# A change to a kernel

A Trainium2 kernel in raw Bass. Each change is traced through the code before it is run; then its result is given, and at the end why.

## The inputs

The reference program's inputs, by name, type and shape:

~~~text
dense_ctx: float32 [512, 16]
ids: int32 [512, 32]
tbl_0: float32 [1250, 32]
tbl_1: float32 [125000, 32]
tbl_2: float32 [125000, 32]
tbl_3: float32 [125000, 32]
tbl_4: float32 [12500, 32]
tbl_5: float32 [12500, 32]
tbl_6: float32 [1250, 32]
tbl_7: float32 [1250, 32]
tbl_8: float32 [125000, 32]
tbl_9: float32 [12500, 32]
tbl_10: float32 [12500, 32]
tbl_11: float32 [125000, 32]
tbl_12: float32 [12500, 32]
tbl_13: float32 [1000, 32]
tbl_14: float32 [125000, 32]
tbl_15: float32 [1000, 32]
tbl_16: float32 [12500, 32]
tbl_17: float32 [125000, 32]
tbl_18: float32 [1000, 32]
tbl_19: float32 [12500, 32]
tbl_20: float32 [1000, 32]
tbl_21: float32 [1000, 32]
tbl_22: float32 [1000, 32]
tbl_23: float32 [1000, 32]
tbl_24: float32 [1250, 32]
tbl_25: float32 [1000, 32]
tbl_26: float32 [1250, 32]
tbl_27: float32 [1000, 32]
tbl_28: float32 [1000, 32]
tbl_29: float32 [1000, 32]
tbl_30: float32 [1250, 32]
tbl_31: float32 [1250, 32]
W_top1: float32 [272, 512]
b_top1: float32 [512]
W_top2: float32 [512, 256]
b_top2: float32 [256]
W_top3: float32 [256, 1]
L0_rec_filter_0: float32 [1, 1024, 128]
L0_rec_filter_1: float32 [1, 4096, 128]
~~~

## The kernel

This version passes the check below. Parts that the changes do not touch are left out, as marked.

~~~python
from contextlib import ExitStack
import numpy as np
import concourse.bass as bass
from concourse import mybir
F32 = mybir.dt.float32
F32R = mybir.dt.float32r
I32 = mybir.dt.int32
U32 = mybir.dt.uint32
ALU = mybir.AluOpType
ACT = mybir.ActivationFunctionType
AX = mybir.AxisListType
B, F, D, N, DENSE = 512, 32, 32, 128, 16
TOP1, TOP2 = 512, 256
STACK = 64 + DENSE + 1
TOP_LOADS = 6
P = 128
BT = P // D
GB = 16
DT = P // GB
TILES = B // BT
TG = 4
GROUPS = TILES // TG
COLS = TG * P
KP = 5
SH = P // F
BANK = 512
HB = BANK // N
NK = F // HB
RING = 6
SLOTS = 3
BUFS = 3
LASTK = KP - 1
WHOLE = 1
SPLIT = KP - WHOLE
UNSPLIT = 2
WARM_UP = 32
FIRST_ROWS = SLOTS * TG
PICKS = {"first": 0, 0: 1, 1: 2, 2: 3, 3: 4, 4: 5}
PICK_ORDER = (4, 0, 1, 2, 3)
W1_LOADS = 4
ACT_BANKS = ((0, 1, 3, 5, 6),) * TG
PARTNER = {2: 0, 4: 1, 7: 5}
DVE_BANKS = (tuple(PARTNER),) * TG
SCALED = HB * len(ACT_BANKS[0])
FOLD = 6
FOLD_LAST = (6, 6, 6, 6)
HALVES = 2
def signals(banks, g, u, k):
    if k < 0:
        g, u, k = (g, u - 1, k + NK) if u else (g.plus(-1), TG - 1, k + NK)
    return g.times(sum(map(len, banks)), sum(map(len, banks[:u])) + sum(x <= k for x in banks[u]))
class Group:
    def __init__(self, i, r):
        self.i, self.r = (i if 0 <= r < SLOTS else i + r // SLOTS), r % SLOTS
    def plus(self, n):
        return Group(self.i, self.r + n)
    def times(self, k, add=0):
        return self.i * (SLOTS * k) + (self.r * k + add)
    def uses(self, k):
        return self.i * k + k
def wait(engine, semaphore, value):
    if not isinstance(value, int) or value > 0:
        engine.wait_ge(semaphore, value)
def over_groups(engine, body):
    body(Group(0, 0), 0)
    body(Group(0, 1), 1)
    loops = (GROUPS - 2) // SLOTS - 1
    with engine.Fori(0, loops) as i:
        for r in range(2, 2 + SLOTS):
            body(Group(i, r), None)
    for g in range(2 + SLOTS * loops, GROUPS):
        body(Group(g // SLOTS, g % SLOTS), g)
LAST = Group((GROUPS - 1) // SLOTS, (GROUPS - 1) % SLOTS)
def tower(nc, ids_and_bounds, copy_of, ones_of_b, picks, table, dense_x, dense_w, w0a, w0b, w1, wt1, wt2, bt2, wt3, y):
    ctx = ExitStack()
    with ctx:
        def sb(name, shape, dt=F32):
            return ctx.enter_context(nc.sbuf_tensor(name, shape, dt))
        def sem(name):
            return ctx.enter_context(nc.semaphore(name))
        h1_rows = nc.dram_tensor("h1_scratch", [N, B], F32, kind="Internal").ap()
        et = nc.dram_tensor("et_scratch", [2 * F, B * D], F32, kind="Internal").ap()
# ... lines 83 to 106 left out
        csum = sb("csum", [P, SLOTS, N, TG])
# ... lines 108 to 119 left out
        h1 = sb("h1", [P, B])
        c1_end = sb("c1_end", [P, TG, N])
# ... lines 122 to 127 left out
        bt2_sb = sb("bt2_sb", [P, TOP2 // P])
        wt3_sb = sb("wt3_sb", [P, TOP2 // P])
        ones_sb = sb("ones_sb", [P, 1])
        y_sb = sb("y_sb", [1, B])
# ... lines 132 to 137 left out
        a2 = second[:, 0:2, :]
        base_late, a1_late = (second[:, 4, n * P:(n + 1) * P].rearrange("p (j b) -> p j b", b=2 * GB) for n in (0, 1))
        a2_first, a2_sum = (second[:, n, 0:GB * (GROUPS - 2)] for n in (2, 3))
# ... lines 141 to 144 left out
        ps_y = ctx.enter_context(nc.psum_tensor("ps_y", [P, RING, BANK], F32))
        ps_c = ctx.enter_context(nc.psum_tensor("ps_c", [P, COLS], F32))
        ps_h1 = ctx.enter_context(nc.psum_tensor("ps_h1", [P, B], F32))
# ... lines 148 to 184 left out
        first_c_hi = sem("first_c_hi")
        first_c_lo = sem("first_c_lo")
        h0_done = sem("h0_done")
        y_ready = sem("y_ready")
        act_scaled = sem("act_scaled")
        dve_scaled = sem("dve_scaled")
        folded = sem("folded")
        reduced = sem("reduced")
        parts_rectified = sem("parts_rectified")
        c1_ready = sem("c1_ready")
        h1_done = sem("h1_done")
        end_rectified = sem("end_rectified")
        h1_ready = sem("h1_ready")
        c1_turned_ready = sem("c1_turned_ready")
        h1_summed = sem("h1_summed")
        h1_written = [sem(f"h1_written{s}") for s in range(SLOTS)]
        h1_in = sem("h1_in")
        early_h1_hi = sem("early_h1_hi")
        stacked_rest = sem("stacked_rest")
        h1_lo_ready = sem("h1_lo_ready")
        last_h1_lo = sem("last_h1_lo")
        top_hi_ready = sem("top_hi_ready")
        top_lo_ready = sem("top_lo_ready")
        a1_hi_ready = sem("a1_hi_ready")
        a1_lo_ready = sem("a1_lo_ready")
        mm_top = sem("mm_top")
        act_top = sem("act_top")
        dve_top = sem("dve_top")
        a2_weighted = sem("a2_weighted")
        base_kept = sem("base_kept")
        a1_added = sem("a1_added")
        ones_ready = sem("ones_ready")
        y_out = sem("y_out")
        block = ctx.enter_context(nc.Block())
        def buffer_of(g, u):
            return (TG * g.r + u) % BUFS
        def unsplit(g):
            return isinstance(g.i, int) and g.times(1) < UNSPLIT
        def splits_at_once(g):
            return SPLIT if unsplit(g) else 1
        def by_tile(x):
            return x.rearrange("p (b o d) -> p o b d", b=GB, d=DT)
        def before(g, u, n=1):
            return (g, u - n) if u >= n else (g.plus(-1), u + TG - n)
        def fields_folded(g, u):
            return FOLD_LAST[u] if isinstance(g.i, int) and g.times(1) == GROUPS - 1 else FOLD
        def place_of(u, k):
            return HB * ACT_BANKS[u].index(k)
        def bank_of(g, u, k):
            return (NK * (TG * g.r + u) + k) % RING
        free = [ps_y[:, bank_of(LAST, TG - 1, k), :] for k in range(NK - RING, NK)]
        ps_a2, ps_out, ps_out_late = free[0:2], free[3], ps_c[:, :]
        ps_a1_late = ps_c[:, 0:TOP1 // P * 2 * GB].rearrange("p (j b) -> p j b", b=2 * GB)
        ps_a2_late = [bank[:, 0:2 * GB] for bank in (ps_h1, free[2])]
        FIRST_TILE, OTHER_TILES = slice(0, P), slice(P, COLS)
        early, late, last_rows = slice(0, GB * (GROUPS - 2)), slice(GB * (GROUPS - 2), B), slice(GB * (GROUPS - 1), B)
        @block.sync
        def _(sp):
            sp.dma_start(ids_and_bounds_sb[:, :], ids_and_bounds).then_inc(ids_in, 16)
            def filters(n):
                fields = slice(n * F // W1_LOADS, (n + 1) * F // W1_LOADS)
                sp.dma_start(w1_raw[:, fields, :], w1[:, fields, :]).then_inc(w1_in[n], 16)
            sp.dma_start(w0a_sb, w0a).then_inc(w0_in, 16)
            sp.dma_start(w0b_sb, w0b).then_inc(w0_in, 16)
            sp.dma_start(copy_sb[:, :], copy_of).then_inc(w0_in, 16)
            sp.dma_start(picks_sb[:, :, :], picks).then_inc(picks_in, 16)
            filters(0)
            for s in range(SLOTS):
                sp.sem_inc(h1_written[s], 16 * BT)
# ... lines 254 to 256 left out
            def stage(g):
                sp.dma_start(rows_now[:, g.r, :], rows[:, bass.ds(g.times(TG), TG)]).then_inc(rows_staged, 16)
            def send(g, following=False):
                cols = g.times(COLS)
                sp.wait_ge(gathered[g.r], g.uses(16 * TG))
                sp.sem_inc(sp_passed, 1)
                if following:
                    stage(g.plus(1))
                for copy in range(2):
                    here = et[copy * F:(copy + 1) * F, bass.ds(cols, COLS)].rearrange("f (b c) -> b f c", b=BT)
                    sp.dma_start(here, gat[:, g.r, :]).then_inc(et_written, 16)
            def fetch(g):
# ... lines 269 to 276 left out
                def shifted(rows_on, step):
                    return bass.AP(tensor=lead.tensor, offset=lead.offset + rows_on * row,
                                   ap=[[row, F], [step, SH], [1, COLS]])
                sp.dma_start(first[:, :], shifted(0, 0)).then_inc(pairs_in[0], 16)
                for k in range(KP):
                    sp.dma_start(second[:, k, :], shifted(SH * k, row if k < LASTK else 0)).then_inc(pairs_in[k], 16)
            send(Group(0, 1))
            filters(W1_LOADS - 1)
# ... lines 285 to 292 left out
            sp.dma_start(wt2_sb[:, :, :], wt2.rearrange("(k p) n -> p k n", p=P)).then_inc(top_in, 16)
            sp.dma_start(wt3_sb[:, :], wt3).then_inc(top_in, 16)
            sp.dma_start(bt2_sb[:, :], bt2).then_inc(top_in, 16)
            sp.dma_start(dense_x_sb[:, :], dense_x).then_inc(top_in, 16)
            def write_h1(g):
                sp.wait_ge(h1_summed, g.times(1, 1))
                sp.sem_inc(sp_passed, 1)
                for j in range(BT):
                    lead = h1_rows[D * j:D * j + 1, bass.ds(g.times(GB), GB)]
                    there = bass.AP(tensor=lead.tensor, offset=lead.offset, ap=[[BT, BT], [B, D], [1, BT]])
                    sp.dma_start(there, h1_sums[:, g.r, BT * j:BT * (j + 1)]).then_inc(h1_written[g.r], 16)
            def body(g, number):
                if number is None or number > 1:
                    write_h1(g.plus(-2))
                if number is None or number + SLOTS < GROUPS:
                    send(g.plus(SLOTS), number is None or number + SLOTS + 1 < GROUPS)
                    fetch(g.plus(SLOTS))
            over_groups(sp, body)
            for s in range(SLOTS):
                sp.wait_ge(h1_written[s], 16 * BT * (len(range(s, GROUPS - 2, SLOTS)) + 1))
            sp.dma_start(h1[:, early], h1_rows[:, early]).then_inc(h1_in, 16)
            sp.wait_ge(act_top, 3)
            sp.wait_ge(dve_top, 5)
            sp.dma_start(y, y_sb[:, :]).then_inc(y_out, 16)
            sp.wait_ge(y_out, 16)
        @block.gpsimd
        def _(pool):
            def gather(g, tiles):
                if 0 in tiles:
                    pool.wait_ge(es_ready, g.times(1, 1 - SLOTS))
                    wait(pool, et_written, g.times(32, -32 * SLOTS))
                    pool.wait_ge(rows_staged, g.times(16, 16 * (1 - SLOTS)))
                    pool.sem_inc(pool_passed, 1)
                for u in tiles:
                    pool.indirect_dma_start(
                        out=gat[:, g.r, u * D:(u + 1) * D], out_offset=None, in_=table,
                        in_offset=bass.IndirectOffsetOnAxis(ap=rows_now[:, g.r, u:u + 1], axis=0),
                    ).then_inc(gathered[g.r], 16)
            def split_z(g, k):
                pool.wait_ge(z_hi_ready, g.times(SPLIT, k + 1 - WHOLE))
                wait(pool, l0_done, g.times(1))
                nc.gpsimd.tensor_tensor(z_lo[:, k, :], z[:, k, :], z_hi[:, k, :].bitcast(F32),
                                        ALU.subtract).then_inc(z_lo_ready, splits_at_once(g))
            def multiply(g, k):
                pool.wait_ge(pairs_in[k], g.times(32 if k == 0 else 16))
                if k < WHOLE or (isinstance(g.i, int) and g.times(1) <= UNSPLIT):
                    wait(pool, l0_done, g.times(1))
                else:
                    wait(pool, z_lo_ready, g.times(SPLIT, k + 1 - KP))
                nc.gpsimd.tensor_tensor(z[:, k, :], first[:, :], second[:, k, :], ALU.mult).then_inc(z_ready, 1)
            def fold(g, u):
                count = fields_folded(g, u)
                folded_banks = ACT_BANKS[u][:(2 * count - 1) // HB + 1]
                pool.wait_ge(act_scaled, signals(ACT_BANKS, g, u, folded_banks[-1]))
                pool.wait_ge(dve_scaled, signals(DVE_BANKS, g, u, max(k for k in DVE_BANKS[u] if PARTNER[k] in folded_banks)))
                buf = buffer_of(g, u)
                low, high = prod[:, buf, 0:count // 2, :, :], prod[:, buf, count // 2:count, :, :]
                nc.gpsimd.tensor_tensor(high, high, low, ALU.add).then_inc(folded, 1)
            def stack_rest(rounded, whole, at):
                nc.gpsimd.tensor_tensor(rounded[at, :], whole[at, :], rounded[at, :].bitcast(F32),
                                        ALU.subtract).then_inc(stacked_rest, 1)
# ... lines 354 to 366 left out
            Z_AT_FIRST = {0: ((1, 0), (1, 1), (1, 2)), 1: ((1, 3), (1, 4)), 3: ((2, 0),)}
            Z_LO_AT_FIRST = {2: (4,)}
            Z_AT = {0: ((1, 1), (1, 2), (1, 3)), 1: ((1, 4),), 3: ((2, 0),)}
            Z_LO_AT = {1: (1, 2), 2: (3, 4)}
            def body(g, number):
                more = number is None or number + 1 < GROUPS
                gathered_at = {2: range(TG)} if number == 0 else {2: (0,), 3: (1, 2, 3)}
                for u in range(TG):
# ... lines 375 to 383 left out
                    if (number, u) == (GROUPS - 1, 0):
                        pool.wait_ge(top_hi_ready, 4)
                        pool.wait_ge(folded, LAST.times(TG))
                        stack_rest(dense_x_r, dense_x_sb, slice(32, 32 + DENSE))
                        pool.wait_ge(stacked_rest, 1)
                        stack_rest(dense_w_r, dense_w_sb, slice(64, STACK))
                        pool.wait_ge(stacked_rest, 2)
                    if (number, u) == (GROUPS - 1, 1):
# ... lines 392 to 397 left out
                        pool.wait_ge(l0_done, GROUPS)
                        nc.gpsimd.tensor_copy(h1_hi[:, early], h1[:, early]).then_inc(early_h1_hi, 1)
                        pool.wait_ge(early_h1_hi, 1)
                        nc.gpsimd.tensor_tensor(h1_lo[:, early], h1[:, early], h1_hi[:, early].bitcast(F32),
# ... lines 402 to 421 left out
        def _(act):
            def split_z(g, k):
                act.wait_ge(z_ready, g.times(KP, k + 1))
                wait(act, l0_done, g.times(1))
                nc.scalar.activation(z_hi[:, k, :], z[:, k, :], ACT.Copy,
                                     scale=copy_sb[:, 0:1] if k == LASTK else 1.0).then_inc(z_hi_ready, splits_at_once(g))
            def round_z(tiles, hi_ready, count):
                nc.scalar.activation(by_tile(z_hi[:, LASTK, :])[:, tiles], by_tile(z[:, LASTK, :])[:, tiles], ACT.Copy,
                                     scale=copy_sb[:, 0:1]).then_inc(hi_ready, count)
            def rectify_first(at, out_of, hi_ready):
                nc.scalar.activation(c_hi[:, 0, at], out_of[:, at], ACT.Relu).then_inc(hi_ready, 1)
            def rectify_hi(g):
                act.wait_ge(l0_done, g.times(1, 1))
                if not isinstance(g.i, int) or g.i > 0:
                    act.wait_ge(h0_done, g.times(1, 1 - SLOTS))
                nc.scalar.activation(c_hi[:, g.r, :], ps_c[:, :], ACT.Relu).then_inc(c_hi_ready, 1)
            def rectify_parts(g):
                act.wait_ge(reduced, g.times(TG * HALVES, TG * HALVES))
                wait(act, c1_ready, g.times(1))
                nc.scalar.activation(c1_parts[:, :, :], csum[:, g.r, :, :], ACT.Relu).then_inc(parts_rectified, 1)
            def rectify_end(u):
                act.wait_ge(reduced, LAST.times(TG * HALVES, (u + 1) * HALVES))
                nc.scalar.activation(c1_end[:, u, :], csum[:, LAST.r, :, u], ACT.Relu).then_inc(end_rectified, 1)
            def scale(g, u, k):
                if k == ACT_BANKS[u][0]:
                    if u == 0:
                        act.wait_ge(es_ready, g.times(1, 1))
                    wait(act, reduced, g.times(TG * HALVES, (u + 1 - BUFS) * HALVES))
                act.wait_ge(y_ready, g.times(TG * NK, u * NK + k + 1))
                for j in range(HB):
                    h, place = HB * k + j, place_of(u, k) + j
                    last = nc.scalar.activation(prod[:, buffer_of(g, u), place // 2, :, place % 2],
                                                ps_y[:, bank_of(g, u, k), j * N:(j + 1) * N], ACT.Copy,
                                                scale=es[:, g.r, u, h:h + 1])
                last.then_inc(act_scaled, 1)
            def round_w1(banks):
                for k in banks:
                    act.wait_ge(w1_in[k * W1_LOADS // NK], 16)
                    nc.scalar.activation(w1_hi[:, k * HB:(k + 1) * HB, :], w1_raw[:, k * HB:(k + 1) * HB, :],
                                         ACT.Copy).then_inc(w1_hi_ready, 1)
            act.wait_ge(picks_in, 16)
            nc.scalar.activation(picks_r[:, :, :], picks_sb[:, :, :], ACT.Copy).then_inc(picks_ready, 1)
            round_w1((0, 1))
            act.wait_ge(spread_zeroed, 2)
            act.wait_ge(gathered[0], 16 * TG)
            for q in range(BT):
                at = slice(q * F, (q + 1) * F)
                nc.scalar.activation(spread_hi[at, q * P:(q + 1) * P], gat[at, 0, :], ACT.Copy).then_inc(spread_hi_ready, 1)
            act.wait_ge(picked, 1)
            nc.scalar.activation(first_picked, ps_y[:, PICKS["first"], :], ACT.Copy).then_inc(first_copied, 1)
            act.wait_ge(w0_in, 48)
            act.wait_ge(first_z, 1)
            round_z(slice(0, 1), first_z_hi, 1)
            round_w1((2, 3))
            act.wait_ge(l0_first, 1)
            rectify_first(FIRST_TILE, ps_h1, first_c_hi)
            round_w1((4, 5))
            def body(g, number):
                more = number is None or number + 1 < GROUPS
                for u in range(TG):
                    for k in range(NK):
                        if number == 0 and (u, k) == (0, 3):
                            act.wait_ge(z_ready, KP)
                            round_z(slice(1, TG), z_hi_ready, SPLIT)
                            round_w1((6, 7))
                        if number == 0 and (u, k) == (0, 5):
                            act.wait_ge(l0_done, 1)
                            rectify_first(OTHER_TILES, ps_c, c_hi_ready)
                        if number == GROUPS - 1 and (u, k) in A1_HI_AT:
                            rectify_a1(A1_HI_AT.index((u, k)))
                        if k in ACT_BANKS[u]:
                            scale(g, u, k)
                        for (n, chunk), at in (Z_HI_AT_FIRST if number == 0 else Z_HI_AT).items():
                            if at == (u, k) and (number is None or number + n < GROUPS):
                                split_z(g.plus(n), chunk)
                        if (u, k) == (1, 6) and number != 0:
                            rectify_parts(g.plus(-1))
                        if number == GROUPS - 1 and (u, k) in ((2, 7), (3, 5)):
                            rectify_end(u - 2)
                        if more and (u, k) == (3, 1):
                            rectify_hi(g.plus(1))
            Z_HI_AT_FIRST = {(1, 4): (2, 1)}
            Z_HI_AT = {(1, 1): (0, 3), (1, 2): (0, 5), (1, 3): (1, 0), (1, 4): (1, 5)}
            A1_HI_AT = ((2, 1), (2, 5), (3, 1), (3, 5))
            def rectify_a1(j):
                act.wait_ge(mm_top, j + 1)
                nc.scalar.activation(base_late[:, j, :], ps_c[:, late], ACT.Copy).then_inc(base_kept, 1)
                nc.scalar.activation(a1_hi[j][:, early], ps_c[:, early], ACT.Relu).then_inc(a1_hi_ready, 1)
            over_groups(act, body)
            rectify_end(2)
            act.wait_ge(mm_top, 5)
            nc.scalar.activation(a2[:, 0, early], ps_a2[0][:, early], ACT.Relu, bias=bt2_sb[:, 0:1]).then_inc(act_top, 1)
            act.wait_ge(act_top, 1)
            nc.scalar.activation(a2_first, a2[:, 0, early], ACT.Copy, scale=wt3_sb[:, 0:1]).then_inc(a2_weighted, 1)
            rectify_end(3)
            act.wait_ge(h1_done, 2)
            nc.scalar.activation(h1[:, late], ps_h1[:, late], ACT.Copy).then_inc(h1_ready, 1)
            act.wait_ge(mm_top, 8)
            nc.scalar.activation(y_sb[:, early], ps_out[0:1, early], ACT.Copy).then_inc(act_top, 1)
            act.wait_ge(mm_top, 9)
            nc.scalar.activation(a2[:, 0, late], ps_a2_late[0], ACT.Relu, bias=bt2_sb[:, 0:1]).then_inc(act_top, 1)
        @block.vector
        def _(dve):
            nc.vector.memset(warm.bitcast(F32), 0.0).then_inc(warm_zeroed, 1)
            nc.vector.memset(spread_hi.bitcast(F32), 0.0).then_inc(spread_zeroed, 1)
            nc.vector.memset(spread_lo.bitcast(F32), 0.0).then_inc(spread_zeroed, 1)
            nc.vector.memset(ones_sb[:, :], 1.0).then_inc(ones_ready, 1)
            nc.vector.memset(rows[:, TILES:TILES + TG], 0).then_inc(rows_past, 1)
            dve.wait_ge(ids_in, 16)
            for part, at in ((slice(0, FIRST_ROWS), 0), (slice(FIRST_ROWS, TILES), 4)):
                nc.vector.tensor_copy(idf[:, part], ids_sb[:, part]).then_inc(rows_step, 1)
                dve.wait_ge(rows_step, at + 1)
                nc.vector.tensor_scalar(neg[:, part], idf[:, part], 0.0, bounds_sb[:, 1:2], ALU.is_lt,
                                        ALU.mult).then_inc(rows_step, 1)
                dve.wait_ge(rows_step, at + 2)
                nc.vector.scalar_tensor_tensor(out=neg[:, part], in0=idf[:, part], scalar=bounds_sb[:, 2:3], in1=neg[:, part],
                                               op0=ALU.add, op1=ALU.add).then_inc(rows_step, 1)
                dve.wait_ge(rows_step, at + 3)
                nc.vector.tensor_scalar(rows[:, part], neg[:, part], bounds_sb[:, 2:3], bounds_sb[:, 0:1], ALU.max,
                                        ALU.min).then_inc(rows_step, 1)
            dve.wait_ge(w0_in, 48)
            nc.vector.tensor_tensor(w0_sum[:, :, :], w0a_sb, w0b_sb, ALU.add).then_inc(w0_step, 1)
            dve.wait_ge(w0_step, 1)
            nc.vector.tensor_copy(w0_hi[:, :, :], w0_sum[:, :, :]).then_inc(w0_step, 1)
# ... lines 546 to 548 left out
            nc.vector.scalar_tensor_tensor(out=w0_lo[:, LASTK, :], in0=w0_hi[:, LASTK, :].bitcast(F32), scalar=copy_sb[:, 1:2],
                                           in1=w0_sum[:, LASTK, :], op0=ALU.mult, op1=ALU.add).then_inc(w_ready, 1)
            def turn(g):
                dve.wait_ge(gathered[g.r], g.uses(16 * TG))
                nc.vector.transpose(es[:, g.r, :, :], gat[:, g.r, :].rearrange("p (u o d) -> p o u d", u=TG, d=DT)).then_inc(es_ready, 1)
            def multiply_picked(k, tiles, done):
                out, rows_of_first, rows_of_second = (by_tile(x)[:, tiles] for x in (z[:, k, :], first_picked, ps_y[:, PICKS[k], :]))
                nc.vector.tensor_tensor(out, rows_of_first, rows_of_second, ALU.mult).then_inc(done, 1)
            def multiply_others(k):
                multiply_picked(k, slice(1, TG), z_ready)
            def rest_z(tiles, lo_ready, count):
                low, whole, high = (by_tile(x[:, LASTK, :])[:, tiles] for x in (z_lo, z, z_hi))
                nc.vector.tensor_tensor(low, whole, high.bitcast(F32), ALU.subtract).then_inc(lo_ready, count)
            def rest_first(at, out_of, hi_ready, lo_ready):
                dve.wait_ge(hi_ready, 1)
                nc.vector.scalar_tensor_tensor(out=c_lo[:, 0, at], in0=out_of[:, at], scalar=0.0, in1=c_hi[:, 0, at].bitcast(F32),
                                               op0=ALU.max, op1=ALU.subtract).then_inc(lo_ready, 1)
            def rest_c(g):
                dve.wait_ge(c_hi_ready, g.times(1, 1))
                nc.vector.scalar_tensor_tensor(out=c_lo[:, g.r, :], in0=ps_c[:, :], scalar=0.0, in1=c_hi[:, g.r, :].bitcast(F32),
                                               op0=ALU.max, op1=ALU.subtract).then_inc(c_lo_ready, 1)
            def sum_h0(g):
                dve.wait_ge(c_lo_ready, g.times(1, 1))
                nc.vector.tensor_reduce(
                    h0[:, bass.ds(g.times(GB), GB)],
                    c_both[:, g.r, :].bitcast(F32).rearrange("p (o b d) -> p b o d", b=GB, d=DT),
                    AX.XY, ALU.add).then_inc(h0_done, 1)
            def scale(g, u, k):
                if k == DVE_BANKS[u][0]:
# ... lines 578 to 581 left out
                for j in range(HB):
                    h, place = HB * k + j, place_of(u, PARTNER[k]) + j
                    summed = prod[:, buffer_of(g, u), place // 2, :, place % 2]
                    last = nc.vector.scalar_tensor_tensor(out=summed, in0=ps_y[:, bank_of(g, u, k), j * N:(j + 1) * N],
                                                          scalar=es[:, g.r, u, h:h + 1], in1=summed,
                                                          op0=ALU.mult, op1=ALU.add)
                last.then_inc(dve_scaled, 1)
            def reduce(g, u, half):
                if half == 0:
                    dve.wait_ge(folded, g.times(TG, u + 1))
                    dve.wait_ge(act_scaled, signals(ACT_BANKS, g, u, NK - 1))
                    dve.wait_ge(dve_scaled, signals(DVE_BANKS, g, u, NK - 1))
                maps = slice(half * N // HALVES, (half + 1) * N // HALVES)
                nc.vector.tensor_reduce(csum[:, g.r, maps, u], prod[:, buffer_of(g, u), fields_folded(g, u) // 2:SCALED // 2, maps, :].rearrange("p a n t -> p n a t"),
                                        AX.XY, ALU.add).then_inc(reduced, 1)
            def add_parts(g):
                dve.wait_ge(parts_rectified, g.times(1, 1))
                nc.vector.tensor_reduce(c1[:, g.r, :], c1_parts[:, :, :], AX.X, ALU.add).then_inc(c1_ready, 1)
            def turn_c1(g):
                dve.wait_ge(c1_ready, g.times(1, 1))
                nc.vector.transpose(c1_turned[:, :], c1[:, g.r, :]).then_inc(c1_turned_ready, 1)
            def sum_c1(g):
                dve.wait_ge(c1_turned_ready, g.times(1, 1))
                dve.wait_ge(h1_written[g.r], g.uses(16 * BT))
                nc.vector.tensor_reduce(h1_sums[:, g.r, :], c1_turned[:, :].rearrange("p (j b d) -> p (j b) d", j=BT, d=DT),
                                        AX.X, ALU.add).then_inc(h1_summed, 1)
            def rest_w1(k):
                dve.wait_ge(w1_hi_ready, k + 1)
                part = slice(k * HB, (k + 1) * HB)
                nc.vector.tensor_tensor(w1_lo[:, part, :], w1_raw[:, part, :],
                                        w1_hi[:, part, :].bitcast(F32), ALU.subtract).then_inc(w1_lo_ready, 1)
            rest_w1(0)
            rest_w1(1)
# ... lines 615 to 635 left out
            def body(g, number):
                more = number is None or number + 1 < GROUPS
                for u in range(TG):
                    for k in range(NK):
                        if number == 0 and (u, k) == (0, 2):
                            rest_w1(4)
                        if number == 0 and (u, k) == (0, 4):
                            rest_w1(5)
                            dve.wait_ge(z_hi_ready, SPLIT)
                            dve.wait_ge(z_ready, KP)
                            rest_z(slice(1, TG), z_lo_ready, SPLIT)
                        if number == 0 and (u, k) == (0, 7):
                            rest_first(OTHER_TILES, ps_c, c_hi_ready, c_lo_ready)
                        if number == GROUPS - 1 and (u, k) in A1_LO_AT:
                            rest_a1(A1_LO_AT.index((u, k)))
                        if k in DVE_BANKS[u]:
                            scale(g, u, k)
                        if number == 0 and (u, k) == (1, 2):
                            sum_h0(g)
                        closing = number == GROUPS - 1 and u == 3
                        if k == 2 and closing:
                            reduce(g, 2, 0)
                        elif k == 2 and not (number == 0 and u < 2):
                            reduce(*before(g, u, 2), 1)
                        if (u, k) == (2, 4) and number != 0:
                            add_parts(g.plus(-1))
                        if k == 6 and closing:
                            reduce(g, 2, 1)
                        elif k == 6 and not (number == 0 and u == 0):
                            reduce(*before(g, u), 0)
                        if number == GROUPS - 1 and (u, k) == (2, 7):
                            reduce(g, 1, 1)
                        if number != 0 and (u, k) == (0, 4):
                            sum_h0(g)
                        if number is None or 0 < number < GROUPS - 1:
                            if (u, k) == (2, 7):
                                turn_c1(g.plus(-1))
                            if (u, k) == (3, 4):
                                sum_c1(g.plus(-1))
                        if more and (u, k) == (2, 3):
                            turn(g.plus(1))
                        if more and (u, k) == (3, 3):
                            rest_c(g.plus(1))
            A1_LO_AT = ((2, 2), (2, 7), (3, 2), (3, 5))
            def rest_a1(j):
                dve.wait_ge(base_kept, j + 1)
                dve.wait_ge(a1_hi_ready, j + 1)
                nc.vector.scalar_tensor_tensor(out=a1_lo[j][:, early], in0=ps_c[:, early], scalar=0.0, in1=a1_hi[j][:, early].bitcast(F32),
                                               op0=ALU.max, op1=ALU.subtract).then_inc(a1_lo_ready, 1)
            over_groups(dve, body)
            for half in range(HALVES):
                reduce(LAST, TG - 1, half)
            dve.wait_ge(mm_top, 6)
            nc.vector.tensor_scalar(a2[:, 1, early], ps_a2[1][:, early], bt2_sb[:, 1:2], 0.0, ALU.add, ALU.max).then_inc(dve_top, 1)
            dve.wait_ge(dve_top, 1)
            dve.wait_ge(a2_weighted, 1)
            nc.vector.scalar_tensor_tensor(out=a2_sum, in0=a2[:, 1, early], scalar=wt3_sb[:, 1:2], in1=a2_first,
                                           op0=ALU.mult, op1=ALU.add).then_inc(dve_top, 1)
            dve.wait_ge(mm_top, 7)
            dve.wait_ge(base_kept, TOP1 // P)
            nc.vector.tensor_tensor(a1_late[:, :, :], ps_a1_late, base_late[:, :, :], ALU.add).then_inc(a1_added, 1)
            dve.wait_ge(a1_added, 1)
            nc.vector.tensor_scalar(a1_late[:, :, :], a1_late[:, :, :], 0.0, None, ALU.max).then_inc(dve_top, 1)
            dve.wait_ge(mm_top, 10)
            nc.vector.tensor_scalar(a2[:, 1, late], ps_a2_late[1], bt2_sb[:, 1:2], 0.0, ALU.add, ALU.max).then_inc(dve_top, 1)
            dve.wait_ge(mm_top, 11)
            nc.vector.tensor_copy(y_sb[:, late], ps_out_late[0:1, late]).then_inc(dve_top, 1)
        @block.tensor
        def _(pe):
            def layer0(g, k):
                if k == 0:
                    wait(pe, c_lo_ready, g.times(1))
                if k < WHOLE or (unsplit(g) and k < LASTK):
                    pe.wait_ge(z_ready, g.times(KP, k + 1))
                    nc.tensor.matmul(ps_c[:, :], w0_sum[:, k, :], z[:, k, :].rearrange("p (b o d) -> p o b d", b=GB, d=DT),
                                     start=(k == 0), stop=False)
                    return
                pe.wait_ge(z_lo_ready, g.times(SPLIT, k + 1 - WHOLE))
                high, low = (x[:, k, :].rearrange("p (b o d) -> p o b d", b=GB, d=DT) for x in (z_hi, z_lo))
                if k == LASTK:
                    nc.tensor.matmul(ps_c[:, :], w0_lo[:, k, :], low, start=False, stop=True).then_inc(l0_done, 1)
                    return
                nc.tensor.matmul(ps_c[:, :], w0_hi[:, k, :], high, start=(k == 0), stop=False)
                nc.tensor.matmul(ps_c[:, :], w0_lo[:, k, :], high, start=False, stop=False)
                nc.tensor.matmul(ps_c[:, :], w0_hi[:, k, :], low, start=False, stop=False)
            def layer1(g, u, k, number, parts=("hi", "lo")):
# ... lines 722 to 739 left out
                elif k == 0 and u == (1 if number == 0 else 0):
                    pe.wait_ge(c_lo_ready, g.times(1, 1))
                nc.tensor.matmul(out, lo, w_hi, start=False, stop=True).then_inc(y_ready, 1)
            def sum_h1(g):
                pe.wait_ge(c1_ready, g.times(1, 1))
                pe.wait_ge(ones_in, 16)
                nc.tensor.matmul(ps_h1[:, bass.ds(g.times(GB), GB)], c1[:, g.r, :], ones_b[:, :],
                                 start=True, stop=True).then_inc(h1_done, 1)
            pe.wait_ge(warm_zeroed, 1)
            for n in range(WARM_UP):
# ... lines 750 to 752 left out
            for load in ("first",) + PICK_ORDER:
# ... lines 754 to 756 left out
                if load == "first":
                    pe.wait_ge(spread_lo_ready, BT)
                nc.tensor.matmul(out, picks_of, spread_lo, start=False, stop=True).then_inc(picked, 1)
            def first_layer0(k, tiles, out):
                if k < LASTK:
                    pe.wait_ge(*((first_z, PICK_ORDER.index(k) + 1) if tiles.start == 0 else (z_ready, k + 1)))
                    return nc.tensor.matmul(out, w0_sum[:, k, :], by_tile(z[:, k, :])[:, tiles], start=(k == 0), stop=False)
                pe.wait_ge(*((first_z_lo, 1) if tiles.start == 0 else (z_lo_ready, SPLIT)))
                return nc.tensor.matmul(out, w0_lo[:, k, :], by_tile(z_lo[:, k, :])[:, tiles], start=False, stop=True)
            def first_tile(k):
                return first_layer0(k, slice(0, 1), ps_h1[:, FIRST_TILE])
            def other_tiles(k):
                return first_layer0(k, slice(1, TG), ps_c[:, OTHER_TILES])
# ... lines 770 to 774 left out
            Z_USED_AT_FIRST = ((1, 6), (2, 1), (2, 4), (2, 6), (3, 0))
            Z_USED_AT = ((0, 6), (1, 6), (2, 1), (2, 4), (2, 6))
# ... lines 777 to 802 left out
            TOP_AT = ((2, 0), (2, 4), (3, 0), (3, 3))
            def top1(j):
# ... lines 805 to 816 left out
                out = ps_c[:, early]
                nc.tensor.matmul(out, wt1_hi[:, 1, cols], h1_hi[:, early], start=False, stop=False)
                nc.tensor.matmul(out, wt1_lo[:, 1, cols], h1_hi[:, early], start=False, stop=False)
                nc.tensor.matmul(out, wt1_hi[:, 1, cols], h1_lo[:, early], start=False, stop=True).then_inc(mm_top, 1)
            def top2(j, k):
                cols = slice(j * P, (j + 1) * P)
                nc.tensor.matmul(ps_a2[j][:, early], wt2_hi[:, k, cols], a1_hi[k][:, early], start=(k == 0), stop=False)
                nc.tensor.matmul(ps_a2[j][:, early], wt2_lo[:, k, cols], a1_hi[k][:, early], start=False, stop=False)
                return nc.tensor.matmul(ps_a2[j][:, early], wt2_hi[:, k, cols], a1_lo[k][:, early], start=False,
                                        stop=(k == TOP1 // P - 1))
            def top3(k, out, columns):
                return nc.tensor.matmul(out[0:1, columns], wt3_sb[:, k:k + 1], a2[:, k, columns], start=(k == 0),
                                        stop=(k == TOP2 // P - 1))
            def sum_end(u):
                pe.wait_ge(end_rectified, u + 1)
                return nc.tensor.matmul(ps_h1[:, last_rows], c1_end[:, u, :], ones_b[:, :], start=(u == 0), stop=(u == TG - 1))
            over_groups(pe, body)
            pe.wait_ge(act_scaled, signals(ACT_BANKS, LAST, TG - 1, NK - RING + 1))
            pe.wait_ge(dve_scaled, signals(DVE_BANKS, LAST, TG - 1, NK - RING + 1))
            for k in range(TOP1 // P):
                pe.wait_ge(a1_lo_ready, k + 1)
                last = top2(0, k)
            last.then_inc(mm_top, 1)
            sum_end(0)
            for k in range(TOP1 // P):
                last = top2(1, k)
                if k == 0:
                    sum_end(1)
                if k == 1:
                    sum_end(2)
            last.then_inc(mm_top, 1)
            sum_end(3).then_inc(h1_done, 1)
            pe.wait_ge(base_kept, TOP1 // P)
            pe.wait_ge(h1_ready, 1)
            for j in range(TOP1 // P):
                last = nc.tensor.matmul(ps_a1_late[:, j, :], wt1_sb[:, 1, j * P:(j + 1) * P], h1[:, late], start=(j == 0),
                                        stop=(j == TOP1 // P - 1))
            last.then_inc(mm_top, 1)
            pe.wait_ge(act_scaled, signals(ACT_BANKS, LAST, TG - 1, NK - RING + 3))
            pe.wait_ge(dve_scaled, signals(DVE_BANKS, LAST, TG - 1, NK - RING + 3))
            pe.wait_ge(ones_ready, 1)
            pe.wait_ge(dve_top, 2)
            nc.tensor.matmul(ps_out[0:1, early], ones_sb[:, :], a2_sum, start=True, stop=True).then_inc(mm_top, 1)
            pe.wait_ge(dve_top, 3)
            for j in range(TOP2 // P):
                for k in range(TOP1 // P):
                    last = nc.tensor.matmul(ps_a2_late[j], wt2_sb[:, k, j * P:(j + 1) * P], a1_late[:, k, :],
                                            start=(k == 0), stop=(k == TOP1 // P - 1))
                last.then_inc(mm_top, 1)
            pe.wait_ge(act_top, 3)
            top3(0, ps_out_late, late)
            pe.wait_ge(dve_top, 4)
            top3(1, ps_out_late, late).then_inc(mm_top, 1)
def filters_by_bank(w1):
    return np.ascontiguousarray(w1.reshape(F, N, N).transpose(1, 0, 2))
def row_picks():
    step, same = (np.zeros((F, P + P // 2), np.float32) for _ in range(2))
    for p in range(P + P // 2):
        step[(p // SH + p % SH) % F, p] = 1
        same[p // SH % F, p] = 1
    return np.stack([step, same], 1)
def pair_rows():
    a = np.full((F, SH, KP), F * F)
    b = np.full((F, SH, KP), F * F)
# ... lines 881 to 891 left out
    return a.reshape(P, KP), b.reshape(P, KP)
def stacked(rows, last):
    out = np.zeros((STACK, rows.shape[1]), np.float32)
    for at in (0, 32, 64):
        out[at:at + DENSE] = rows
    for at in (0, 64):
        out[at + DENSE] = last
    return out
def kernel(**inputs):
# ... lines 901 to 908 left out
    arrays = {
        "ids_and_bounds": np.concatenate([
            x["ids"].reshape(GROUPS, BT, TG, F).transpose(1, 3, 0, 2).reshape(P, TILES).astype(np.int32),
            np.tile(np.stack([bases + counts - 1, counts, bases], 1).astype(np.float32), (BT, 1)).view(np.int32)], 1),
        "copy_of": np.tile(np.array([[0, 0], [1, 0], [0, -1], [0, 0]], np.float32), (F, 1)),
        "ones_of_b": np.kron(np.eye(GB, dtype=np.float32), np.ones((DT, 1), np.float32)),
        "picks": np.tile(row_picks(), (BT, 1, 1)),
# ... lines 916 to 927 left out
    args = [nc.dram_tensor(n, a.shape, mybir.dt.from_np(a.dtype), kind="ExternalInput").ap() for n, a in arrays.items()]
    y = nc.dram_tensor("y", (1, B), F32, kind="ExternalOutput").ap()
# ... lines 930 to 933 left out
~~~

## The check

Each version is built for the chip and then run in the instruction-level simulator with its race detector on. The run must end, and the outputs must be finite and agree with the reference within bounds. A version can fail by a data race, a semaphore race, a deadlock, NaN or inf, wrong values, a read of memory that it has not written, or a refusal by the build. The simulator fills memory that was never written with NaN and refuses most reads of bytes that still belong to an earlier tile.

## Change 1, to the kernel above

~~~diff
--- before.py
+++ after.py
@@ -194,6 +194,7 @@
         c1_ready = sem("c1_ready")
         h1_done = sem("h1_done")
         end_rectified = sem("end_rectified")
+        last_rectified = sem("last_rectified")
         h1_ready = sem("h1_ready")
         c1_turned_ready = sem("c1_turned_ready")
         h1_summed = sem("h1_summed")
@@ -238,6 +239,7 @@
         ps_a2_late = [bank[:, 0:2 * GB] for bank in (ps_h1, free[2])]
         FIRST_TILE, OTHER_TILES = slice(0, P), slice(P, COLS)
         early, late, last_rows = slice(0, GB * (GROUPS - 2)), slice(GB * (GROUPS - 2), B), slice(GB * (GROUPS - 1), B)
+        early_of_act, early_of_dve = slice(0, GB * (GROUPS - 2) // 2), slice(GB * (GROUPS - 2) // 2, GB * (GROUPS - 2))
         @block.sync
         def _(sp):
             sp.dma_start(ids_and_bounds_sb[:, :], ids_and_bounds).then_inc(ids_in, 16)
@@ -311,7 +313,7 @@
             for s in range(SLOTS):
                 sp.wait_ge(h1_written[s], 16 * BT * (len(range(s, GROUPS - 2, SLOTS)) + 1))
             sp.dma_start(h1[:, early], h1_rows[:, early]).then_inc(h1_in, 16)
-            sp.wait_ge(act_top, 3)
+            sp.wait_ge(act_top, 4)
             sp.wait_ge(dve_top, 5)
             sp.dma_start(y, y_sb[:, :]).then_inc(y_out, 16)
             sp.wait_ge(y_out, 16)
@@ -496,7 +498,7 @@
                                 split_z(g.plus(n), chunk)
                         if (u, k) == (1, 6) and number != 0:
                             rectify_parts(g.plus(-1))
-                        if number == GROUPS - 1 and (u, k) in ((2, 7), (3, 5)):
+                        if number == GROUPS - 1 and (u, k) in ((2, 7), (3, 6)):
                             rectify_end(u - 2)
                         if more and (u, k) == (3, 1):
                             rectify_hi(g.plus(1))
@@ -513,13 +515,12 @@
             nc.scalar.activation(a2[:, 0, early], ps_a2[0][:, early], ACT.Relu, bias=bt2_sb[:, 0:1]).then_inc(act_top, 1)
             act.wait_ge(act_top, 1)
             nc.scalar.activation(a2_first, a2[:, 0, early], ACT.Copy, scale=wt3_sb[:, 0:1]).then_inc(a2_weighted, 1)
-            rectify_end(3)
-            act.wait_ge(h1_done, 2)
-            nc.scalar.activation(h1[:, late], ps_h1[:, late], ACT.Copy).then_inc(h1_ready, 1)
+            act.wait_ge(mm_top, 7)
+            nc.scalar.activation(a2[:, 1, early], ps_a2[1][:, early], ACT.Relu, bias=bt2_sb[:, 1:2]).then_inc(act_top, 1)
             act.wait_ge(mm_top, 8)
-            nc.scalar.activation(y_sb[:, early], ps_out[0:1, early], ACT.Copy).then_inc(act_top, 1)
-            act.wait_ge(mm_top, 9)
             nc.scalar.activation(a2[:, 0, late], ps_a2_late[0], ACT.Relu, bias=bt2_sb[:, 0:1]).then_inc(act_top, 1)
+            act.wait_ge(mm_top, 10)
+            nc.scalar.activation(y_sb[:, early_of_act], ps_out[0:1, early_of_act], ACT.Copy).then_inc(act_top, 1)
         @block.vector
         def _(dve):
             nc.vector.memset(warm.bitcast(F32), 0.0).then_inc(warm_zeroed, 1)
@@ -653,15 +654,13 @@
                         if number == 0 and (u, k) == (1, 2):
                             sum_h0(g)
                         closing = number == GROUPS - 1 and u == 3
-                        if k == 2 and closing:
-                            reduce(g, 2, 0)
+                        if k in (2, 3) and closing:
+                            reduce(g, 2, k - 2)
                         elif k == 2 and not (number == 0 and u < 2):
                             reduce(*before(g, u, 2), 1)
                         if (u, k) == (2, 4) and number != 0:
                             add_parts(g.plus(-1))
-                        if k == 6 and closing:
-                            reduce(g, 2, 1)
-                        elif k == 6 and not (number == 0 and u == 0):
+                        if k == 6 and not closing and not (number == 0 and u == 0):
                             reduce(*before(g, u), 0)
                         if number == GROUPS - 1 and (u, k) == (2, 7):
                             reduce(g, 1, 1)
@@ -685,19 +684,23 @@
             over_groups(dve, body)
             for half in range(HALVES):
                 reduce(LAST, TG - 1, half)
+            dve.wait_ge(reduced, LAST.times(TG * HALVES, TG * HALVES))
+            nc.vector.tensor_scalar(c1_end[:, TG - 1, :], csum[:, LAST.r, :, TG - 1], 0.0, None, ALU.max).then_inc(last_rectified, 1)
+            dve.wait_ge(h1_done, 2)
+            nc.vector.tensor_copy(h1[:, late], ps_h1[:, late]).then_inc(h1_ready, 1)
             dve.wait_ge(mm_top, 6)
-            nc.vector.tensor_scalar(a2[:, 1, early], ps_a2[1][:, early], bt2_sb[:, 1:2], 0.0, ALU.add, ALU.max).then_inc(dve_top, 1)
-            dve.wait_ge(dve_top, 1)
-            dve.wait_ge(a2_weighted, 1)
-            nc.vector.scalar_tensor_tensor(out=a2_sum, in0=a2[:, 1, early], scalar=wt3_sb[:, 1:2], in1=a2_first,
-                                           op0=ALU.mult, op1=ALU.add).then_inc(dve_top, 1)
-            dve.wait_ge(mm_top, 7)
             dve.wait_ge(base_kept, TOP1 // P)
             nc.vector.tensor_tensor(a1_late[:, :, :], ps_a1_late, base_late[:, :, :], ALU.add).then_inc(a1_added, 1)
             dve.wait_ge(a1_added, 1)
             nc.vector.tensor_scalar(a1_late[:, :, :], a1_late[:, :, :], 0.0, None, ALU.max).then_inc(dve_top, 1)
+            dve.wait_ge(act_top, 2)
+            dve.wait_ge(a2_weighted, 1)
+            nc.vector.scalar_tensor_tensor(out=a2_sum, in0=a2[:, 1, early], scalar=wt3_sb[:, 1:2], in1=a2_first,
+                                           op0=ALU.mult, op1=ALU.add).then_inc(dve_top, 1)
+            dve.wait_ge(mm_top, 9)
+            nc.vector.tensor_scalar(a2[:, 1, late], ps_a2_late[1], bt2_sb[:, 1:2], 0.0, ALU.add, ALU.max).then_inc(dve_top, 1)
             dve.wait_ge(mm_top, 10)
-            nc.vector.tensor_scalar(a2[:, 1, late], ps_a2_late[1], bt2_sb[:, 1:2], 0.0, ALU.add, ALU.max).then_inc(dve_top, 1)
+            nc.vector.tensor_copy(y_sb[:, early_of_dve], ps_out[0:1, early_of_dve]).then_inc(dve_top, 1)
             dve.wait_ge(mm_top, 11)
             nc.vector.tensor_copy(y_sb[:, late], ps_out_late[0:1, late]).then_inc(dve_top, 1)
         @block.tensor
@@ -828,7 +831,7 @@
                 return nc.tensor.matmul(out[0:1, columns], wt3_sb[:, k:k + 1], a2[:, k, columns], start=(k == 0),
                                         stop=(k == TOP2 // P - 1))
             def sum_end(u):
-                pe.wait_ge(end_rectified, u + 1)
+                pe.wait_ge(*((end_rectified, u + 1) if u < TG - 1 else (last_rectified, 1)))
                 return nc.tensor.matmul(ps_h1[:, last_rows], c1_end[:, u, :], ones_b[:, :], start=(u == 0), stop=(u == TG - 1))
             over_groups(pe, body)
             pe.wait_ge(act_scaled, signals(ACT_BANKS, LAST, TG - 1, NK - RING + 1))
@@ -837,35 +840,33 @@
                 pe.wait_ge(a1_lo_ready, k + 1)
                 last = top2(0, k)
             last.then_inc(mm_top, 1)
-            sum_end(0)
-            for k in range(TOP1 // P):
-                last = top2(1, k)
-                if k == 0:
-                    sum_end(1)
-                if k == 1:
-                    sum_end(2)
-            last.then_inc(mm_top, 1)
-            sum_end(3).then_inc(h1_done, 1)
+            for u in range(TG - 1):
+                sum_end(u)
+            top2(1, 0)
+            sum_end(TG - 1).then_inc(h1_done, 1)
+            top2(1, 1)
             pe.wait_ge(base_kept, TOP1 // P)
             pe.wait_ge(h1_ready, 1)
             for j in range(TOP1 // P):
                 last = nc.tensor.matmul(ps_a1_late[:, j, :], wt1_sb[:, 1, j * P:(j + 1) * P], h1[:, late], start=(j == 0),
                                         stop=(j == TOP1 // P - 1))
             last.then_inc(mm_top, 1)
+            top2(1, 2)
+            top2(1, 3).then_inc(mm_top, 1)
             pe.wait_ge(act_scaled, signals(ACT_BANKS, LAST, TG - 1, NK - RING + 3))
             pe.wait_ge(dve_scaled, signals(DVE_BANKS, LAST, TG - 1, NK - RING + 3))
-            pe.wait_ge(ones_ready, 1)
-            pe.wait_ge(dve_top, 2)
-            nc.tensor.matmul(ps_out[0:1, early], ones_sb[:, :], a2_sum, start=True, stop=True).then_inc(mm_top, 1)
-            pe.wait_ge(dve_top, 3)
+            pe.wait_ge(dve_top, 1)
             for j in range(TOP2 // P):
                 for k in range(TOP1 // P):
                     last = nc.tensor.matmul(ps_a2_late[j], wt2_sb[:, k, j * P:(j + 1) * P], a1_late[:, k, :],
                                             start=(k == 0), stop=(k == TOP1 // P - 1))
                 last.then_inc(mm_top, 1)
+            pe.wait_ge(ones_ready, 1)
+            pe.wait_ge(dve_top, 2)
+            nc.tensor.matmul(ps_out[0:1, early], ones_sb[:, :], a2_sum, start=True, stop=True).then_inc(mm_top, 1)
             pe.wait_ge(act_top, 3)
             top3(0, ps_out_late, late)
-            pe.wait_ge(dve_top, 4)
+            pe.wait_ge(dve_top, 3)
             top3(1, ps_out_late, late).then_inc(mm_top, 1)
 def filters_by_bank(w1):
     return np.ascontiguousarray(w1.reshape(F, N, N).transpose(1, 0, 2))
~~~

### Trace

1. The diff, hunk by hunk.
- New semaphore `last_rectified`.
- New slices `early_of_act` (0:240) and `early_of_dve` (240:480), since GROUPS is 32 and early is 0:480.
- SP waits `act_top` 4 instead of 3 before storing y.
- ACT: `rectify_end(1)` moves from (3,5) to (3,6).
- ACT tail: drops `rectify_end(3)` and the h1 late copy, gains the relu of `ps_a2[1]`, and copies y columns 0:240 only.
- DVE loop: both halves of tile 2's reduce now sit at k=2 and k=3 of the closing tile.
- DVE tail: rectifies `c1_end[:,3]`, copies h1 late, moves `a1_late` ahead of `a2_sum`, and copies y columns 240:480.
- PE: `sum_end(3)` waits `last_rectified`; `top2(1,*)` is split around the late layer; `ps_out` comes after `ps_a2_late`.

2. PSUM map. LAST is i=10, r=1. `bank_of(LAST,3,k)` is (56+k)%6, so k=2..7 gives slots 4,5,0,1,2,3. Hence `ps_a2` is slots 4 and 5, `free[2]` is slot 0, and `ps_out` is slot 1. `ps_a2_late` is `ps_h1` and slot 0. `ps_out_late` and `ps_a1_late` lie in `ps_c`.

3. PE's `mm_top` values after the four `top1` calls: `top2(0,3)` gives 5, late a1 gives 6, `top2(1,3)` gives 7, late a2 gives 8 and 9, `ps_out` gives 10, and the last `top3` gives 11. Consumers: ACT waits 5, 7, 8, 10; DVE waits 6, 9, 10, 11. Each value names the product read next.

4. Other counters. `dve_top`: a1_late 1, a2_sum 2, a2 late 3, y 240:480 4, y late 5. PE waits 1, 2, 3 and SP waits 5. `act_top`: a2[0] early 1, a2[1] early 2, a2[0] late 3, y 0:240 4. ACT waits 1, DVE waits 2, PE waits 3 and SP waits 4. Each of these counters has one incrementing engine, so the values are not ambiguous.

5. Can the tail deadlock? PE reaches `sum_end(2)` needing `rectify_end(2)`. ACT issues that before its `mm_top` 5 wait, and it needs only tile 2 reduced, done by DVE at (3,3). `sum_end(3)` needs `last_rectified`, which DVE raises after its own reduces. DVE then waits `h1_done` 2, which PE gives before it waits `h1_ready`. DVE's `mm_top` 6 follows from `h1_ready`. ACT's relu at 7 feeds `a2_sum`, while PE goes on through 8 and 9 needing only `dve_top` 1. No cycle appears.

6. Reduce order at the close: (1,0) at (2,6), (1,1) at (2,7), (2,0) at (3,2), (2,1) at (3,3), then tile 3's two halves. The `reduced` order is as before. The new wait in DVE is LAST.times(8,8) = 10*24+8+8 = 256, which is 32 groups times 8. It covers both halves of tile 3 before `csum[..., 3]` is read. `rectify_end(1)` waits 252, met after (1,1). The hidden part of DVE `scale` has no moved operand here.

7. Does the interleaving disturb accumulation? `sum_end` accumulates in `ps_h1` and `top2(1,k)` in slot 5, which are different banks. Late a1 starts in `ps_c` after `a1_lo_ready` 4 and `base_kept` 4, so earlier readers of that bank are finished. Its j=0 matmul clears the bits, and j=1..3 write disjoint columns and overwrite. `top2(1,0)` starts slot 5 once, and k=1..3 add to it.

8. Reuse of `ps_h1` by late a2[0]: the last reader is now DVE's `tensor_copy` into `h1[:, late]`. PE waited `h1_ready`, then `dve_top` 1. Slot 0 and slot 1 are freed by the `NK - RING + 3` waits (k up to 5). `ps_c` is rewritten by `top3(0)` after DVE's a1 read, ordered by `dve_top` 1. These close.

9. SBUF side. `a2[:,1,early]` is written by ACT and read by DVE after `act_top` 2. `a2_first` is covered by `a2_weighted` 1. `a2_sum` is `second[:,3]`, base and a1 late share `second[:,4]` in separate 128-column parts. `c1_end[:,3]` is written by DVE and read after `last_rectified` 1. The y pieces 0:240, 240:480 and 480:512 cover all of `y_sb`. Nothing stays unwritten.

10. Can the two engines now meet in one PSUM bank? ACT: `act.wait_ge(mm_top, 10)` then `y_sb[:, early_of_act], ps_out[0:1, early_of_act]`. DVE: `dve.wait_ge(mm_top, 10)` then `y_sb[:, early_of_dve], ps_out[0:1, early_of_dve]`. Both read partition 0 of slot 1, bytes 0:960 and 960:1920 of the same 2 KiB bank. The Trainium skill's PSUM page says any two different engines on one bank × quadrant collide, ScalarE read with VectorE read and disjoint columns included.

11. Is there an edge between those two reads? ACT's preceding wait is `mm_top` 8 for a2[0] late. DVE's preceding wait is `mm_top` 9 for a2[1] late. After `mm_top` 10 ACT raises `act_top` 4, which only SP waits for. DVE raises `dve_top` 4, and no engine but SP waits at 4 or above. PE's `act_top` 3 and `dve_top` 3 waits concern the instructions before. So neither read precedes the other by any semaphore.

12. Would timing keep them apart anyway? Both engines finish short 32-column operations while PE runs the 480-column fp32 matmul for `ps_out`, so both are probably parked on `mm_top` 10 and released together. Each then streams 240 elements from the bank, and the reads overlap.

13. Does the old code contain the same pattern? `rest_c`, `rest_first` and `rest_a1` read a bank that ACT reads too, but each waits for ACT's `c_hi_ready`, first hi, or `a1_hi_ready` and `base_kept`. The scale banks are split between the engines by k. The old tail had ACT alone on `ps_out`. The pair in step 10 is therefore new and stands out as the sole unordered sharing among the changed lines.

14. Weighing: counts, reuse, accumulation and progress hold. The one fault is the unordered ACT and DVE reads of the `ps_out` bank after `mm_top` 10, likely on the normal schedule. The values would otherwise be right, and nothing fails earlier. The remaining doubt is whether the detector reports a read against a read. The forecast is a PSUM bank conflict.

Verdict before the run: it fails with a data race (chance of passing: 13 in 100).

### Result

The version failed with a data race.

~~~text
PsumBankConflict: PSUM bank conflict (core 0): Activation READ(ps_y) and the earlier DVE READ(ps_y) both use PSUM bank 1, partitions 0-31, and nothing orders them: the earlier instruction is DVE instruction #2030 and engine Activation is only synchronized with DVE instructions through #2028.
Prior Instruction I-3405 : DVE TensorCopy wait:S[mm_top]>=10 out=[dt.float32@y_sb_set+240:[[512, 1], [1, 240]]] in=[dt.float32@ps_y_set+752:[[3072, 1], [1, 240]]]  update:S[dve_top]++1
Current Instruction I-2185 : ACT Activation wait:S[mm_top]>=10 out=[dt.float32@y_sb_set:[[512, 1], [1, 240]]] in=[dt.float32@ps_y_set+512:[[3072, 1], [1, 240]], 0, 1, 0] func=ActivationFunctionType.Copy  update:S[act_top]++1
~~~

## Trying a fix

Steps 10 and 11 name this fault: DVE I-3405 (#2030, `ps_y_set+752`) and Activation I-2185 (`ps_y_set+512`) wait only for `mm_top` 10 and share bank 1. A repair needs one edge; DVE waiting for `act_top` 4 keeps both halves and adds no semaphore.

~~~diff
--- before.py
+++ after.py
@@ -701,4 +701,5 @@
             nc.vector.tensor_scalar(a2[:, 1, late], ps_a2_late[1], bt2_sb[:, 1:2], 0.0, ALU.add, ALU.max).then_inc(dve_top, 1)
             dve.wait_ge(mm_top, 10)
+            dve.wait_ge(act_top, 4)
             nc.vector.tensor_copy(y_sb[:, early_of_dve], ps_out[0:1, early_of_dve]).then_inc(dve_top, 1)
             dve.wait_ge(mm_top, 11)
~~~

`act_top` reaches 4 only when ACT's read of `ps_out` completes, so DVE's read of that bank follows it. ACT needs `mm_top` 10, which PE gives after `dve_top` 2, already raised by then, so no cycle forms. No count changes. The remaining risk is a second fault hidden behind the first, in the last `top3` pair or the final copy; both keep their own waits and use `ps_c`. Chance of passing: 92 in 100.

The patched version passed the check.

The pass confirms that the one wait removes the bank conflict, and that no second fault stood behind it in the simulator; the patched version was not run on a chip. The patch cures the fault but gives up the overlap of the two `ps_out` copies, and DVE's `y_sb[:, late]` copy queues behind both. "A repair needs one edge" is too narrow: putting the halves in different banks would also serve.

## Why change 1 failed

The deciding rule comes from the message and from the Trainium skill's PSUM page: two engines on one bank × quadrant at once collide, reads against reads included. Before the change, ACT alone copied `ps_out` for the whole early range, so no second reader of that bank had to be ordered. By that page, if the reads overlap on a chip, the run completes with status 1004 and colliding readers mostly get wrong data; this version was not run there.

The trace in hindsight. Steps 10 and 11 decided it, and they hold. Recounted and right: slots 4,5,0,1,2,3, `mm_top` 5 to 11, `reduced` 252 and 256, bytes 0:960 and 960:1920.

Step 12's timing is a likelihood that the message does not measure. Step 6 set aside DVE `scale`, which is partly left out. The result settles step 14's doubt: the detector does report a read against a read. The patched version's pass supports, in the simulator, that counts, reuse and progress hold, since it keeps the increments and adds one wait. The trace named no second fault, and none showed.

To carry over. When one engine's evacuation of a PSUM result is split by columns between ScalarE and VectorE, check that the halves lie in different banks or in different 32-partition quadrants, or that a semaphore orders the two reads; disjoint columns and a shared wait on the matmul do not.
